# A change to a kernel

A Trainium2 kernel in raw Bass. Each change is traced through the code before it is run; then its result is given, and at the end why.

## The inputs

From the reference program:

~~~python
kernel_name = 'mk_decoder_preln_d1_seqx_r4_6cbac6'
~~~

The reference program's inputs, by name, type and shape:

~~~text
x: float32 [4, 512, 256]
ctx_1024: float32 [4, 1601, 256]
mask_BxSxS2_bk1: bool [4, 512, 1601]
L0_attn_W_in: float32 [1024, 256]
L0_attn_W_conv: float32 [512, 1, 4]
L0_attn_b_conv: float32 [512]
L0_attn_W_x: float32 [32, 512]
L0_attn_W_dt: float32 [512, 512]
L0_attn_b_dt: float32 [512]
L0_attn_W_out: float32 [256, 512]
L0_attn_A_log: float32 [512, 16]
L0_attn_D: float32 [512]
L0_xattn_Wq: float32 [256, 256]
L0_xattn_bq: float32 [256]
L0_xattn_Wk: float32 [256, 256]
L0_xattn_bk: float32 [256]
L0_xattn_Wv: float32 [256, 256]
L0_xattn_bv: float32 [256]
L0_xattn_Wo: float32 [256, 256]
L0_xattn_bo: float32 [256]
L0_ffn_Wg: float32 [8, 256]
L0_ffn_W1: float32 [8, 704, 256]
L0_ffn_W2: float32 [8, 704, 256]
L0_ffn_W3: float32 [8, 256, 704]
~~~

## The kernel

This version passes the check below. Parts that the changes do not touch are left out, as marked.

~~~python
from contextlib import ExitStack
import concourse.bass as bass
from concourse import mybir
F32 = mybir.dt.float32
F32R = mybir.dt.float32r
I32 = mybir.dt.int32
U32 = mybir.dt.uint32
U8 = mybir.dt.uint8
ACT = mybir.ActivationFunctionType
ALU = mybir.AluOpType
AX_X = mybir.AxisListType.X
P = 128
EPS = 1e-5
MASKED = -1000000000.0
HEAVY = 2.0 ** 70
NEG_HUGE = -3.0e38
def at(i, n=1):
    return bass.ds(i, n)
def wait(eng, sem, value):
    if isinstance(value, int) and value <= 0:
        return
    eng.wait_ge(sem, value)
def decoder_kernel(nc, io, dims):
    B, S, D, S2, DI, NST, TAPS, E, HF = dims
    KD = D // P
    KI = DI // P
    T = S // P
    G = B * T
    KC = -(-S2 // P)
    S2_LAST = S2 - (KC - 1) * P
    CH = -(-S2 // 4)
    CHUNKS = [(c * CH, min(S2, (c + 1) * CH)) for c in range(4)]
    KH = -(-HF // P)
    H_LAST = HF - (KH - 1) * P
    HH = HF // 2
    NT = (2 * B * S + E * (P - 1)) // P
    ffn_sorted = nc.dram_tensor("ffn_sorted", [NT * P, D], F32).ap()
    xn3_dram = nc.dram_tensor("xn3_dram", [G * P, D], F32).ap()
    b_dram = nc.dram_tensor("b_dram", [B, NST * S], F32).ap()
    top = ExitStack()
    with top:
        def sem(name):
            return top.enter_context(nc.semaphore(name))
        def buf(ctx, name, shape, dt=F32):
            return ctx.enter_context(nc.sbuf_tensor(name, shape, dt))
        x_all = buf(top, "x_all", [P, G, D])
        ident = buf(top, "ident", [P, P])
        scores = buf(top, "scores", [P, G, E])
        mixer_phase(nc, io, dims, locals(), sem, buf)
        routed_ffn_phase(nc, io, dims, locals(), sem, buf)
STEADY = {
    "warm": {},
# ... lines 53 to 72 left out
FILL = {
# ... lines 74 to 80 left out
FIRST = {
# ... lines 82 to 90 left out
LAST = {
# ... lines 92 to 108 left out
DRAIN = {
# ... lines 110 to 123 left out
def mixer_phase(nc, io, dims, env, sem, buf):
    B, S, D, S2, DI, NST, TAPS, E, HF = dims
    KD, KI, T, KC = env["KD"], env["KI"], env["T"], env["KC"]
# ... lines 127 to 129 left out
    STEPS = KI * NST
    NPT = -(-KC // 4)
    NAV = -(-KC // 2)
    NB = 4
    HS = 8
    DS = 2
    QCH = len(CHUNKS)
    with ExitStack() as ctx:
        def sb(name, shape, dt=F32):
            return buf(ctx, name, shape, dt)
        def ps(name):
            return ctx.enter_context(nc.psum_tensor(name, [P, 512], F32))
# ... lines 142 to 193 left out
        CONV_BANKS = (pm[1], pm[0], pm[1], pm[0])
        RES_BANKS = (pm[1], pm[0], pm[1], pm[0])
        DT_BANKS = (pm[1], pm[0], pm[0], pm[0])
        xn_m = sim[:, 1, 0:T * D].rearrange("p (t d) -> p t d", t=T)
        XN = (xn_m, xn, xn)
        x_ld, xr_ld, wi_ld, w_ld, wa_ld, b_st, b_ld, ctx_ld, mask_ld, tok_st, res_st = (
            sem(n) for n in ("x_ld", "xr_ld", "wi_ld", "w_ld", "wa_ld", "b_st", "b_ld", "ctx_ld", "mask_ld", "tok_st", "res_st"))
        zero_ok, id_zero, id_ok, ones_ok, eps_ok, a_exp, a_ok, bias_b, setup_mm, setup_ok = (
            sem(n) for n in ("zero_ok", "id_zero", "id_ok", "ones_ok", "eps_ok", "a_exp", "a_ok", "bias_b", "setup_mm", "setup_ok"))
        ip_mm, res_mm, res_ev, conv_step, silu_ok, b_mm, b_ev, res_ok, dt_mm, sp_step, pos_ok, dt_ok, dtx_ok, tap_ok = (
            sem(n) for n in ("ip_mm", "res_mm", "res_ev", "conv_step", "silu_ok", "b_mm", "b_ev", "res_ok", "dt_mm", "sp_step",
                             "pos_ok", "dt_ok", "dtx_ok", "tap_ok"))
        da_ok, u_ok, scan_ok, sum_ok, yT_ok, back_mm, y_ok, yg_ok, op_mm, x1_ok = (
            sem(n) for n in ("da_ok", "u_ok", "scan_ok", "sum_ok", "yT_ok", "back_mm", "y_ok", "yg_ok", "op_mm", "x1_ok"))
        q_mm, q_ok, c_mm, c_ok, s_mm, fill_ok, pick_ok, nmax_ok, exp_ok, rinv_ok = (
            sem(n) for n in ("q_mm", "q_ok", "c_mm", "c_ok", "s_mm", "fill_ok", "pick_ok",
                             "nmax_ok", "exp_ok", "rinv_ok"))
        pt_mm, pt_ok, av_mm, av_ok, o_mm, xc_ok, x2_ok, r_mm, r_ok = (
            sem(n) for n in ("pt_mm", "pt_ok", "av_mm", "av_ok", "o_mm", "xc_ok", "x2_ok", "r_mm", "r_ok"))
        pair_ok = [sem(f"pair_ok{b}") for b in range(B)]
        LN = [{k: sem(f"ln{i}_{k}") for k in ("stat", "mv", "log", "r0", "newton", "xn", "tr", "xT")}
              for i in range(3)]
        XNT = (xnT_m, xnT_a, xnT_a)
        LN_BANKS = (pm, pa, pa)
        def rows(b, t):
            return x_all[:, b * T + t, :]
        def of_row(t, b, j):
            return t[:, (b % 2) * KI + j, :]
        def ln_statistics(dve, i, b):
            s, (stat, mv, log, r, tmp, shift) = LN[i], ln_buf[i]
            for t in range(T):
                nc.vector.bn_stats(stat[:, t, :], rows(b, t)).then_inc(s["stat"], 1)
            dve.wait_ge(s["stat"], b * T + T)
            for t in range(T):
                nc.vector.bn_aggr(mv[:, t, :], stat[:, t, :]).then_inc(s["mv"], 1)
        def ln_root(act, i, b):
            s, (stat, mv, log, r, tmp, shift) = LN[i], ln_buf[i]
            if i == 0 and b == 0:
                act.wait_ge(eps_ok, 1)
            act.wait_ge(s["mv"], b * T + T)
            nc.scalar.activation(log[:], mv[:, :, 1], ACT.Ln, bias=eps[:]).then_inc(s["log"], 1)
            act.wait_ge(s["log"], b + 1)
            nc.scalar.activation(r[:], log[:], ACT.Exp, scale=-0.5).then_inc(s["r0"], 1)
        def refined(i, b):
            return b * 5 - (2 if i == 0 and b > 0 else 0)
# ... lines 239 to 253 left out
        def ln_normalise(act, i, b):
            s, (stat, mv, log, r, tmp, shift) = LN[i], ln_buf[i]
            act.wait_ge(s["newton"], refined(i, b) + 5)
            for t in range(T):
                nc.scalar.activation(XN[i][:, t, :], rows(b, t), ACT.Identity, bias=shift[:, t:t + 1],
                                     scale=r[:, t:t + 1]).then_inc(s["xn"], 1)
        def ln_normalise_here(dve, i, b):
            s, (stat, mv, log, r, tmp, shift) = LN[i], ln_buf[i]
            dve.wait_ge(s["newton"], refined(i, b) + 3)
            for t in range(T):
                nc.vector.tensor_scalar(XN[i][:, t, :], rows(b, t), mv[:, t, 0:1], r[:, t:t + 1],
                                        ALU.subtract, ALU.mult).then_inc(s["xn"], 1)
        def ln_transpose(pe, i, b, k):
            for t in range(T):
                pe.wait_ge(LN[i]["xn"], b * T + t + 1)
                last = nc.tensor.transpose(LN_BANKS[i][k][:, t * P:(t + 1) * P], XN[i][:, t, k * P:(k + 1) * P], ident[:])
            last.then_inc(LN[i]["tr"], 1)
        def ln_evacuate(act, i, b):
            for k in range(KD):
                act.wait_ge(LN[i]["tr"], b * KD + k + 1)
                nc.scalar.copy(XNT[i][:, k, :], LN_BANKS[i][k][:]).then_inc(LN[i]["xT"], 1)
        with nc.Block() as block:
# ... lines 276 to 295 left out
                def context(b):
                    wait(sp, av_mm, b * T)
                    wait(sp, s_mm, b * QCH * T)
                    wait(sp, ctx_ld, b * 48)
                    full = (KC - 1) * P
                    sp.dma_start(ctx_t[:], io["ctxT"][b].rearrange("(k p) s -> p k s", p=P)).then_inc(ctx_ld, 16)
                    sp.dma_start(ctx_n[:, 0:KC - 1, :], io["ctx"][b, 0:full, :].rearrange(
                        "(c p) d -> p c d", p=P)).then_inc(ctx_ld, 16)
                    sp.dma_start(ctx_n[0:S2_LAST, KC - 1, :], io["ctx"][b, full:S2, :]).then_inc(ctx_ld, 16)
                def load_mask(b, q):
                    wait(sp, fill_ok, b * T + q - 1)
                    wait(sp, mask_ld, 16 * (b * T + q))
                    sp.dma_start(mask[:, q % 2, 0:S2], io["mask"][b, q * P:(q + 1) * P, :]).then_inc(mask_ld, 16)
                def store_b(b):
                    sp.wait_ge(b_ev, b + 1)
                    sp.dma_start(b_dram[b].rearrange("(n s) -> n s", n=NST), b_row).then_inc(b_st, 16)
                def load_b(b, c):
                    sp.wait_ge(b_st, 16 * (b + 1))
                    n = NST // NB
                    wait(sp, u_ok, b * STEPS - NST + n * (c + 1))
                    wait(sp, b_ld, 16 * (b * NB + c))
                    sp.dma_start(b_all[:, c * n:(c + 1) * n, :], b_dram[at(b), c * n * S:(c + 1) * n * S].to_broadcast(
                        (P, n * S)).rearrange("p (n s) -> p n s", n=n)).then_inc(b_ld, 16)
                def store_tokens(b):
                    for t in range(T):
                        sp.wait_ge(LN[2]["xn"], b * T + t + 1)
                        sp.dma_start(xn3_dram[at(b * S + t * P, P), :], xn[:, t, :]).then_inc(tok_st, 16)
# ... lines 323 to 367 left out
                def times_x(b, j):
                    pool.wait_ge(dt_ok, b * KI + j + 1)
                    wait(pool, yg_ok, b * KI + j - 1)
                    nc.gpsimd.tensor_tensor(dtx[:, j % 2, :], dt_[:, j % 2, :], of_row(xs, b, j), ALU.mult).then_inc(dtx_ok, 1)
                def add_pair(b, i):
                    pool.wait_ge(scan_ok, b * STEPS + i + 1)
                    nc.gpsimd.tensor_tensor(h[:, i % HS, :], h[:, i % HS, :], h[:, (i - 1) % HS, :], ALU.add).then_inc(pair_ok[b], 1)
# ... lines 375 to 417 left out
                def exp_and_ln():
                    nc.scalar.preload_act_table_set("natural_log_exp_and_others")
                exp_and_ln()
                def softplus(b, j):
                    act.wait_ge(dt_mm, b * KI + j + 1)
                    wait(act, dt_ok, b * KI + j)
                    if j == 0:
                        act.wait_ge(b_st, 16 * (b + 1))
                    z, e, n = DT_BANKS[j], dt_[:, j % 2, :], 3 * (b * KI + j)
                    nc.scalar.activation(e, z[:], ACT.Abs, bias=b_dt[:, j:j + 1]).then_inc(sp_step, 1)
                    nc.scalar.activation(sp_pos[:], z[:], ACT.Relu, bias=b_dt[:, j:j + 1]).then_inc(pos_ok, 1)
                    act.wait_ge(sp_step, n + 1)
                    nc.scalar.activation(e, e, ACT.Exp, scale=-1.0).then_inc(sp_step, 1)
                    act.wait_ge(sp_step, n + 2)
                    nc.scalar.activation(e, e, ACT.Ln, bias=1.0).then_inc(sp_step, 1)
                def copy_sums(b, j):
                    act.wait_ge(sum_ok, b * STEPS + NST * (j + 1))
                    nc.scalar.copy(dtx[:, j % 2, :], ysum[:]).then_inc(yT_ok, 1)
                def silus(m):
                    act.wait_ge(conv_step, (TAPS - 1) * (m * KI + KI))
                    for j in range(KI):
                        nc.scalar.activation(of_row(xs, m, j), of_row(xs, m, j), ACT.Silu).then_inc(silu_ok, 1)
                    act.wait_ge(res_ev, m * KI + KI)
                    for j in range(KI):
                        nc.scalar.activation(of_row(gate, m, j), of_row(gate, m, j), ACT.Silu).then_inc(res_ok, 1)
                    exp_and_ln()
# ... lines 444 to 550 left out
                def set_up_biases():
                    dve.wait_ge(ones_ok, 1)
                    dve.wait_ge(wa_ld, 16 * 9)
                    for k in range(KD):
                        nc.vector.tensor_scalar(bk_b[:, k, :], ones, b_qkv[:, 1, k:k + 1], None, ALU.mult).then_inc(bias_b, 1)
                        nc.vector.tensor_scalar(bv_b[:, k, :], ones, b_qkv[:, 2, k:k + 1], None, ALU.mult).then_inc(bias_b, 1)
# ... lines 557 to 569 left out
                def convolve(m, j):
                    x_ps, n = CONV_BANKS[j], (TAPS - 1) * (m * KI + j)
                    if isinstance(m, int) and m == 0:
                        dve.wait_ge(wi_ld, 48)
                    dve.wait_ge(tap_ok, m * KI + j + 1)
                    for s in range(1, TAPS):
                        if s > 1:
                            dve.wait_ge(conv_step, n + s - 1)
                        tail = of_row(xs, m, j)[:, s:S]
                        nc.vector.scalar_tensor_tensor(
                            out=tail, in0=x_ps[:, 0:S - s], scalar=w_conv[:, j, TAPS - 1 - s:TAPS - s],
                            in1=tail, op0=ALU.mult, op1=ALU.add).then_inc(conv_step, 1)
                def add_softplus(b, j):
                    dve.wait_ge(pos_ok, b * KI + j + 1)
                    dve.wait_ge(sp_step, 3 * (b * KI + j + 1))
                    nc.vector.tensor_tensor(dt_[:, j % 2, :], sp_pos[:], dt_[:, j % 2, :], ALU.add).then_inc(dt_ok, 1)
                def read_out(b, j):
                    dve.wait_ge(back_mm, b * KI + j + 1)
                    nc.vector.scalar_tensor_tensor(out=dtx[:, j % 2, :], in0=of_row(xs, b, j), scalar=d_skip[:, j:j + 1],
                                                   in1=ysum[:], op0=ALU.mult, op1=ALU.add).then_inc(y_ok, 1)
                    dve.wait_ge(y_ok, b * KI + j + 1)
                    if isinstance(b, int) and b == 0 and j == 0:
                        dve.wait_ge(res_st, 16)
                        dve.wait_ge(res_st, 16)
                    dve.wait_ge(res_ok, b * KI + j + 1)
                    nc.vector.tensor_tensor(yg[:, j, :], dtx[:, j % 2, :], of_row(gate, b, j), ALU.mult).then_inc(yg_ok, 1)
                def pick(a, q, c):
                    lo, hi = CHUNKS[c]
                    if c == 0:
                        dve.wait_ge(fill_ok, a * T + q + 1)
                    dve.wait_ge(s_mm, a * QCH * T + QCH * q + c + 1)
                    wait(dve, pick_ok, a * QCH * T + QCH * q + c)
                    nc.vector.tensor_tensor_reduce(
                        out=sim[:, q % 2, lo:hi], in0=pa[c % 2][:, 0:hi - lo], in1=sim[:, q % 2, lo:hi], scale=1.0,
                        scalar=run_max[:, q % 2, c - 1:c] if c else NEG_HUGE, op0=ALU.add, op1=ALU.max,
                        accum_out=run_max[:, q % 2, c:c + 1]).then_inc(pick_ok, 1)
                def maximum(a, q):
                    dve.wait_ge(pick_ok, a * QCH * T + QCH * (q + 1))
                    nc.vector.tensor_scalar(row_max[:, q:q + 1], run_max[:, q % 2, QCH - 1:QCH], -1.0, None,
                                            ALU.mult).then_inc(nmax_ok, 1)
# ... lines 610 to 701 left out
            def _(pe):
# ... lines 703 to 723 left out
                def keep_warm(count, bank):
                    for _ in range(count):
                        nc.tensor.transpose(bank[:, 0:P], ident[:], ident[:])
                def project_in(m, j, k, bank, done):
                    last = nc.tensor.matmul(bank[:], w_in[:, k, j * P:(j + 1) * P], xnT_m[:, k, :],
                                            start=k == 0, stop=k == KD - 1)
                    if k == KD - 1:
                        last.then_inc(done, 1)
                def project_dt(b, j, k):
                    last = nc.tensor.matmul(DT_BANKS[j][:], w_dt[:, k, j * P:(j + 1) * P], of_row(xs, b, k),
                                            start=k == 0, stop=k == KI - 1)
                    if k == KI - 1:
                        last.then_inc(dt_mm, 1)
# ... lines 737 to 753 left out
                def turn_sums(b, j):
                    pe.wait_ge(yT_ok, b * KI + j + 1)
                    for t in range(T):
                        last = nc.tensor.transpose(ysum[:, t * P:(t + 1) * P], dtx[:, j % 2, t * P:(t + 1) * P], ident[:])
                    last.then_inc(back_mm, 1)
# ... lines 759 to 934 left out
                        if i == when["router"][t]:
                            if t == 0:
                                pe.wait_ge(LN[2]["xT"], a * KD + KD)
                            for k in range(KD):
                                last = nc.tensor.matmul(pv[:, t * E:(t + 1) * E], xnT_a[:, k, t * P:(t + 1) * P],
                                                        w_g[:, k, :], start=k == 0, stop=k == KD - 1)
                            if t == T - 1:
                                last.then_inc(r_mm, 1)
                def body(b, scan, inp, att_, when):
                    for i in range(STEPS):
                        if not scan and not att_ and i == 0:
                            pe.wait_ge(id_ok, 1)
                        keep_warm(when["warm"].get(i, 0), pm[1] if att_ else da[0])
                        if scan or att_ and i < NST:
                            sum_states(b, i, scan, att_, when)
                        if att_:
                            attention(b - 1, i, scan, inp, when)
                        if scan:
                            mamba_rest(b, i, inp, att_, when)
                        if inp:
                            mamba_in(b, i, scan, att_, when)
                body(-1, False, True, False, FILL)
                body(0, True, True, False, FIRST)
                for b in range(1, B - 1):
                    body(b, True, True, True, STEADY)
                body(B - 1, True, False, True, LAST)
                body(B, False, False, True, DRAIN)
def routed_ffn_phase(nc, io, dims, env, sem, buf):
    B, S, D, S2, DI, NST, TAPS, E, HF = dims
    KD, G, KH, H_LAST, HH, NT = (env[k] for k in ("KD", "G", "KH", "H_LAST", "HH", "NT"))
    x_all, ident, scores = env["x_all"], env["ident"], env["scores"]
    ffn_sorted, xn3_dram = env["ffn_sorted"], env["xn3_dram"]
    NGU = KD * HF
    NW = 2 * NGU + KH * D
    PARTS = ((0, 2 * NGU), (2 * NGU, NW))
    COLS = NT + NT % 2
    LOOP = NT + 2
    WLD = 16 * 5
    with ExitStack() as ctx:
        def sb(name, shape, dt=F32):
            return buf(ctx, name, shape, dt)
        w_raw = sb("w_raw", [P, 2, NW])
        w_hi = sb("w_hi", [P, 2 * NW], F32R)
        w_lo = sb("w_lo", [P, 2 * NW], F32R)
        tok_in = sb("tok_in", [P, 2, D])
        tok = sb("tok", [P, NT, D])
        tokT_hi = sb("tokT_hi", [P, 2, KD * P], F32R)
        tokT_lo = sb("tokT_lo", [P, 2, KD * P], F32R)
        act_ = sb("act_", [P, HF])
        hid = sb("hid", [P, 2, KH * P])
        hidT_hi = sb("hidT_hi", [P, KH, P], F32R)
        hidT_lo = sb("hidT_lo", [P, KH, P], F32R)
        y_sb = sb("y_sb", [P, 2, D])
        tri = sb("tri", [P, P])
        ones = sb("ones2", [P, P])
        iot = sb("iot", [P, P], I32)
        iot_f = sb("iot_f", [P, P])
        num = sb("num", [P, G], I32)
        num_f = sb("num_f", [P, G])
        q_i = sb("q_i", [P, 2, G], I32)
        q_f = sb("q_f", [P, 2, G])
        r_f = sb("r_f", [P, 2, G])
        tok_id = sb("tok_id", [P, NT], U32)
        rev = sb("rev", [P, E])
        tile_id = sb("tile_id", [1, LOOP])
        w_top = sb("w_top", [P, 2, G])
        first = sb("first", [P, 2, G])
        w_low = sb("w_low", [P, 2, G])
        w_part = sb("w_part", [P, 2, G])
        eq = sb("eq", [P, G, E])
        oh = sb("oh", [P, 2, G, E])
        rest = sb("rest", [P, G, E])
        km = sb("km", [P, G])
        both = sb("both", [P, G, E])
        tot = sb("tot", [P, E, G])
        seg = sb("seg", [P, E, G])
        inc = sb("inc", [P, E, G])
        slot = sb("slot", [P, G, E])
        pos_f = sb("pos_f", [P, 2, G])
        pos = sb("pos", [P, 2, G], U32)
        cnt_i = sb("cnt_i", [P, E], I32)
        cnt_f = sb("cnt_f", [P, E])
        tiles = sb("tiles", [P, E])
        tend = sb("tend", [P, E])
        ge = sb("ge", [1, LOOP, E])
        tile_e = sb("tile_e", [1, LOOP])
        tile_expert = sb("tile_expert", [1, LOOP], I32)
        y_one = sb("y_one", [P, G, D])
        y_two = tok[:, 0:G, :]
        place_row = w_lo[:, NW:NW + 2 * G * P].rearrange("p (k g m) -> p k g m", k=2, g=G)
        place_tile = w_lo[:, 0:2 * G * COLS].rearrange("p (k g t) -> p k g t", k=2, g=G)
        hot_tile = tok[:].rearrange("p i d -> p (i d)")[:, 0:2 * G * COLS].rearrange("p (k g t) -> p k g t", k=2, g=G)
        tile_end = sb("tile_end", [1, E + 4], I32)
        silu_scrap = sb("silu_scrap", [P, 1])
        pool_scrap2 = sb("pool_scrap2", [P, 16])
        def ps(name, n=512):
            return ctx.enter_context(nc.psum_tensor(name, [P, n], F32))
        ps_g = [ps("ps_g0"), ps("ps_g1")]
        ps_u = [ps("ps_u0"), ps("ps_u1")]
        ps_x, ps_h0, ps_h1, ps_y = ps("ps_x"), ps("ps_h0"), ps("ps_h1"), ps("ps_y")
        iota_ok, tri_zero, tri_ok, one_ok = (sem(n) for n in ("iota_ok", "tri_zero", "tri_ok", "one_ok"))
        step, mask_ok, rank_mm, pos_ok2, tab_ok = (sem(n) for n in ("step", "mask_ok", "rank_mm", "pos_ok2", "tab_ok"))
        tile_hot, row_hot, id_mm, id_ok = (sem(n) for n in ("tile_hot", "row_hot", "id_mm", "tok_id_ok"))
        out_st = sem("out_st")
        first_ld, wts_ld = ([sem(f"{n}{p}") for p in range(2)] for n in ("first_ld", "wts_ld"))
        hi_ok, w_ok = sem("hi_ok"), sem("w_ok")
        tile_ld, y_st = ([sem(f"{n}{p}") for p in range(2)] for n in ("tile_ld", "y_st"))
        PAIRS = 4
        tok_ld = [sem(f"tok_ld{n}") for n in range(PAIRS)]
        AHEAD = 4
        def so_far(i, p):
            return i * 8 + 16 - 8 * p
        x_mm, xT_hi, xT_lo, gu_mm, silu2_ok, hid_ok, h_mm, hT_hi, hT_lo, y_mm, y_ok2 = (
            sem(n) for n in ("x_mm", "xT_hi", "xT_lo", "gu_mm", "silu2_ok", "hid_ok", "h_mm", "hT_hi", "hT_lo", "y_mm",
                             "y_ok2"))
        low_ld, up_ld, comb = sem("low_ld"), [sem(f"up_ld{g}") for g in range(G // 2)], sem("comb")
        low_in = sem("low_in")
        def load_expert(eng, e, p, done):
            w, full, last = w_raw[:, p, :], (KH - 1) * P, NW - D
            for n, src in enumerate((io["w1T"], io["w2T"])):
                eng.dma_start(w[:, n * NGU:(n + 1) * NGU].rearrange("p (k h) -> p k h", k=KD),
                              src[at(e)].rearrange("a (k p) h -> p (a k) h", p=P)).then_inc(done, 16)
            eng.dma_start(w[:, 2 * NGU:last].rearrange("p (c d) -> p c d", d=D),
                          io["w3T"][at(e), 0:full, :].rearrange("a (c p) d -> p (a c) d", p=P)).then_inc(done, 16)
            for half in range(2):
                eng.dma_start(w[half * H_LAST:(half + 1) * H_LAST, last:NW],
                              io["w3T"][at(e), full:HF, :].rearrange("a p d -> p (a d)")).then_inc(done, 16)
        def gathered(i):
            return 32 * (i // (2 * PAIRS) + 1) - (16 if i == NT - 1 and NT % 2 else 0)
        def reload(eng, e, p, done):
            eng.wait_ge(w_ok, 2 * e + 2)
            load_expert(eng, e + 2, p, done)
        with nc.Block() as block:
            @block.sync
            def _(sp):
                load_expert(sp, 0, 0, first_ld[0])
                load_expert(sp, 1, 1, first_ld[1])
                def load(i, q):
                    come = gathered(i) if isinstance(i, int) else (i - q) * (16 // PAIRS) + 32
                    sp.wait_ge(tok_ld[q // 2], come)
                    sp.dma_start(tok_in[:, q % 2, :], tok[:, at(i), :].rearrange("p a d -> p (a d)")
                                 ).then_inc(tile_ld[q % 2], 16)
                def store(i, p):
                    sp.wait_ge(y_ok2, i + 1)
                    sp.dma_start(ffn_sorted[at(i * P, P), :], y_sb[:, p, :]).then_inc(y_st[p], 16)
                GROUP = 2 * PAIRS
                LAST = (NT - AHEAD) // GROUP * GROUP
                reload(sp, 0, 0, first_ld[0])
                for i in range(2):
                    load(i + AHEAD, (i + AHEAD) % GROUP)
                reload(sp, 1, 1, first_ld[1])
                def store_and_load(i, q):
                    store(i, q % 2)
                    load(i + AHEAD, (q + AHEAD) % GROUP)
                for i in range(2):
                    store(i, i)
                for i in range(2, GROUP):
                    store_and_load(i, i)
                with sp.Fori(1, LAST // GROUP) as j:
                    for q in range(GROUP):
                        store_and_load(GROUP * j + q, q)
                for i in range(LAST, NT - AHEAD):
                    store_and_load(i, i % GROUP)
                for i in range(NT - AHEAD, NT):
                    store(i, i % 2)
                out = io["out"].rearrange("(g p) d -> p g d", p=P)
                for g in range(0, G, 2):
                    sp.wait_ge(comb, g + 2)
                    sp.dma_start(out[:, g:g + 2, :], x_all[:, g:g + 2, :]).then_inc(out_st, 16)
                sp.wait_ge(out_st, 16 * (G // 2))
            @block.gpsimd
            def _(pool):
                nc.gpsimd.iota(iot[:], pattern=[[1, P]], base=0, channel_multiplier=0).then_inc(iota_ok, 1)
                nc.gpsimd.iota(num[:], pattern=[[P, G]], base=0, channel_multiplier=1).then_inc(iota_ok, 1)
                nc.gpsimd.memset(tri[:], 1.0).then_inc(tri_zero, 1)
                nc.gpsimd.memset(ones[:], 1.0).then_inc(one_ok, 1)
                nc.gpsimd.memset(seg[:], 1.0).then_inc(one_ok, 1)
                pool.wait_ge(one_ok, 2)
                nc.gpsimd.memset(seg[:, :, 0:1], 0.0).then_inc(one_ok, 1)
                pool.wait_ge(tri_zero, 1)
                nc.gpsimd.affine_select(out=tri[:], in_=tri[:], compare_op=ALU.is_gt, fill=0.0, base=0,
                                        pattern=[[1, P]], channel_multiplier=-1).then_inc(tri_ok, 1)
                def split(e, p):
                    for n, (lo, hi) in enumerate(PARTS):
                        nc.gpsimd.tensor_copy(w_hi[:, p * NW + lo:p * NW + hi], w_raw[:, p, lo:hi]).then_inc(hi_ok, 1)
                        pool.wait_ge(hi_ok, 2 * e + n + 1)
                        take_wait()
                        nc.gpsimd.tensor_tensor(w_lo[:, p * NW + lo:p * NW + hi], w_raw[:, p, lo:hi],
                                                w_hi[:, p * NW + lo:p * NW + hi].bitcast(F32), ALU.subtract).then_inc(w_ok, 1)
                taken = [0]
                def take_wait():
                    k = taken[0] % 16
                    nc.gpsimd.tensor_tensor(pool_scrap2[:, k:k + 1], ident[:, 0:1], ident[:, 0:1], ALU.mult)
                    taken[0] += 1
                def next_expert(e, p, loaded, count):
                    last_tile = pool.value_load(tile_end[0:1, at(e - 2)], min_val=1, max_val=NT)
                    pool.wait_ge(y_mm, last_tile)
                    take_wait()
                    pool.wait_ge(loaded, count)
                    take_wait()
                    split(e, p)
                pool.wait_ge(id_ok, 1)
                for i in range(NT):
                    if i % 2 == 0 and i >= 2 * PAIRS:
                        pool.wait_ge(tok_ld[i // 2 % PAIRS], gathered(i - 2 * PAIRS))
                    pool.indirect_dma_start(tok[:, i, :], None, xn3_dram,
                                            bass.IndirectOffsetOnAxis(ap=tok_id[:, i:i + 1], axis=0)
                                            ).then_inc(tok_ld[i // 2 % PAIRS], 16)
                pool.wait_ge(tab_ok, 1)
                for p in range(2):
                    next_expert(2 + p, p, first_ld[p], 2 * WLD)
                    reload(pool, 2 + p, p, wts_ld[p])
                with pool.Fori(2, E // 2 - 1) as j:
                    for p in range(2):
                        next_expert(2 * j + p, p, wts_ld[p], WLD * (j - 1))
                        reload(pool, 2 * j + p, p, wts_ld[p])
                for p in range(2):
                    next_expert(E - 2 + p, p, wts_ld[p], WLD * (E // 2 - 2))
                def fetch(y, k, done):
                    for g in range(G):
                        pool.indirect_dma_start(y[:, g, :], None, ffn_sorted,
                                                bass.IndirectOffsetOnAxis(ap=pos[:, k, g:g + 1], axis=0)).then_inc(done(g), 16)
                def stored(n):
                    for p in range(2):
                        stores = pool.value_load(tile_end[0:1, E + 2 * p + n:E + 2 * p + n + 1], min_val=1, max_val=NT)
                        pool.wait_ge(y_st[p], stores * 16)
                        take_wait()
                pool.wait_ge(pos_ok2, 1)
                stored(0)
                fetch(y_one, 0, lambda g: low_ld)
                stored(1)
                fetch(y_two, 1, lambda g: up_ld[g // 2])
            @block.scalar
            def _(act):
                def round_tokens(i, p):
                    act.wait_ge(x_mm, i + 1)
                    wait(act, gu_mm, 2 * (i - 1))
                    nc.scalar.copy(tokT_hi[:, p, :], ps_x[:, 0:KD * P]).then_inc(xT_hi, 1)
                def silu(i):
                    for c in range(2):
                        act.wait_ge(gu_mm, 2 * i + c + 1)
                        wait(act, hid_ok, 2 * (i - 1) + c + 1)
                        nc.scalar.activation(act_[:, c * HH:(c + 1) * HH], ps_g[c][:, 0:HH], ACT.Silu).then_inc(silu2_ok, 1)
                def round_hidden(i):
                    act.wait_ge(h_mm, 2 * i + 2)
                    wait(act, y_mm, i)
                    nc.scalar.copy(hidT_hi[:, 0:4, :], ps_h0[:].rearrange("p (c m) -> p c m", c=4)).then_inc(hT_hi, 1)
                    nc.scalar.copy(hidT_hi[:, 4:KH, :], ps_h1[:, 0:(KH - 4) * P].rearrange("p (c m) -> p c m", m=P)
                                   ).then_inc(hT_hi, 1)
                for p in range(2):
                    act.wait_ge(first_ld[p], WLD)
                    for lo, hi in PARTS:
                        nc.scalar.copy(w_hi[:, p * NW + lo:p * NW + hi], w_raw[:, p, lo:hi]).then_inc(hi_ok, 1)
                nc.scalar.activation(silu_scrap[:], ident[:, 0:1], ACT.Silu)
                round_tokens(0, 0)
                round_tokens(1, 1)
                silu(0)
                def pair(i):
                    for k in range(2):
                        round_hidden(i + k - 1)
                        round_tokens(i + k + 1, k)
                        silu(i + k)
                pair(1)
                with act.Fori(3, NT - 2, 2) as i:
                    pair(i)
                round_hidden(NT - 3)
                round_tokens(NT - 1, 0)
                silu(NT - 2)
                round_hidden(NT - 2)
                silu(NT - 1)
                round_hidden(NT - 1)
            @block.vector
            def _(dve):
                count = [0]
                def chain(ins):
                    ins.then_inc(step, 1)
                    count[0] += 1
                    dve.wait_ge(step, count[0])
                def over_e(t):
                    return t.unsqueeze(2).to_broadcast([P, G, E])
                def over_g(t):
                    return t.unsqueeze(1).to_broadcast([P, G, E])
                dve.wait_ge(iota_ok, 2)
                chain(nc.vector.tensor_copy(num_f[:], num[:]))
                chain(nc.vector.tensor_copy(iot_f[:], iot[:]))
                chain(nc.vector.tensor_copy(cnt_f[:], iot[:, 0:E]))
                chain(nc.vector.tensor_scalar(rev[:], cnt_f[:], -1.0, float(E), ALU.mult, ALU.add))
                chain(nc.vector.tensor_copy(tile_id[:], iot[0:1, 0:LOOP]))
                chain(nc.vector.tensor_copy(rest[:], scores[:]))
                for k in range(2):
                    chain(nc.vector.reduce_max(w_top[:, k, :], rest[:], AX_X))
                    chain(nc.vector.tensor_tensor(eq[:], rest[:], over_e(w_top[:, k, :]), ALU.is_equal))
                    chain(nc.vector.tensor_tensor(eq[:], eq[:], over_g(rev[:]), ALU.mult))
                    chain(nc.vector.reduce_max(km[:], eq[:], AX_X))
                    chain(nc.vector.tensor_tensor(oh[:, k, :, :], eq[:], over_e(km[:]), ALU.is_equal))
                    if k == 0:
                        chain(nc.vector.scalar_tensor_tensor(out=rest[:], in0=oh[:, 0, :, :], scalar=NEG_HUGE, in1=rest[:],
                                                             op0=ALU.mult, op1=ALU.add))
                nc.vector.tensor_tensor(both[:], oh[:, 0, :, :], oh[:, 1, :, :], ALU.add).then_inc(mask_ok, 1)
                dve.wait_ge(rank_mm, 1)
                dve.wait_ge(one_ok, 3)
                chain(nc.vector.tensor_copy(tot[:], ps_u[0][:, 0:G * E].rearrange("p (g e) -> p e g", e=E)))
                flat = "p e g -> p (e g)"
                chain(nc.vector.tensor_tensor_scan(inc[:].rearrange(flat), seg[:].rearrange(flat), tot[:].rearrange(flat),
                                                   0.0, ALU.mult, ALU.add))
                chain(nc.vector.tensor_tensor(tot[:], inc[:], tot[:], ALU.subtract))
                chain(nc.vector.tensor_tensor(slot[:], ps_g[0][:, 0:G * E].rearrange("p (g e) -> p g e", e=E),
                                              tot[:].rearrange("p e g -> p g e"), ALU.add))
                chain(nc.vector.tensor_copy(cnt_f[:], inc[:, :, G - 1]))
                chain(nc.vector.tensor_scalar(cnt_f[:], cnt_f[:], float(P - 1), float(P), ALU.add, ALU.max))
                chain(nc.vector.tensor_copy(cnt_i[:], cnt_f[:]))
                chain(nc.vector.tensor_scalar(cnt_i[:], cnt_i[:], P.bit_length() - 1, None, ALU.arith_shift_right))
                chain(nc.vector.tensor_copy(tiles[:], cnt_i[:]))
                chain(nc.vector.tensor_tensor_scan(tend[:], ones[:, 0:E], tiles[:], 0.0, ALU.mult, ALU.add))
                chain(nc.vector.tensor_tensor(tiles[:], tend[:], tiles[:], ALU.subtract))
                chain(nc.vector.tensor_scalar(tiles[:], tiles[:], float(P), None, ALU.mult))
                chain(nc.vector.tensor_tensor(slot[:], slot[:], over_g(tiles[:]), ALU.add))
                for k in range(2):
                    chain(nc.vector.tensor_tensor(eq[:], oh[:, k, :, :], slot[:], ALU.mult))
                    chain(nc.vector.reduce_sum(pos_f[:, k, :], eq[:], AX_X))
                chain(nc.vector.tensor_tensor(first[:, 0, :], pos_f[:, 0, :], pos_f[:, 1, :], ALU.is_lt))
                chain(nc.vector.tensor_scalar(first[:, 1, :], first[:, 0, :], -1.0, 1.0, ALU.mult, ALU.add))
                chain(nc.vector.tensor_tensor(w_part[:, 0, :], pos_f[:, 0, :], pos_f[:, 1, :], ALU.min))
                chain(nc.vector.tensor_tensor(pos_f[:, 1, :], pos_f[:, 0, :], pos_f[:, 1, :], ALU.max))
                chain(nc.vector.tensor_copy(pos_f[:, 0, :], w_part[:, 0, :]))
                nc.vector.tensor_copy(pos[:], pos_f[:]).then_inc(pos_ok2, 1)
                chain(nc.vector.tensor_copy(q_i[:], pos_f[:]))
                chain(nc.vector.tensor_scalar(q_i[:], q_i[:], P.bit_length() - 1, None, ALU.arith_shift_right))
                chain(nc.vector.tensor_copy(q_f[:], q_i[:]))
                chain(nc.vector.scalar_tensor_tensor(out=r_f[:], in0=q_f[:], scalar=float(-P), in1=pos_f[:],
                                                     op0=ALU.mult, op1=ALU.add))
                for k in range(2):
                    hot = [P, G, COLS]
                    chain(nc.vector.tensor_tensor(hot_tile[:, k], iot_f[:, 0:COLS].unsqueeze(1).to_broadcast(hot),
                                                  q_f[:, k, :].unsqueeze(2).to_broadcast(hot), ALU.is_equal))
                    nc.vector.tensor_tensor(place_tile[:, k, :, :], hot_tile[:, k],
                                            num_f[:].unsqueeze(2).to_broadcast(hot), ALU.mult).then_inc(tile_hot, 1)
                    for g in range(0, G, G // 2):
                        hot_r = [P, G // 2, P]
                        nc.vector.tensor_tensor(place_row[:, k, g:g + G // 2, :], iot_f[:].unsqueeze(1).to_broadcast(hot_r),
                                                r_f[:, k, g:g + G // 2].unsqueeze(2).to_broadcast(hot_r), ALU.is_equal
                                                ).then_inc(row_hot, 1)
                for k in range(2):
                    chain(nc.vector.tensor_tensor(w_part[:, 0, :], w_top[:, 0, :], first[:, k, :], ALU.mult))
                    chain(nc.vector.tensor_tensor(w_part[:, 1, :], w_top[:, 1, :], first[:, 1 - k, :], ALU.mult))
                    chain(nc.vector.tensor_tensor(w_low[:, k, :], w_part[:, 0, :], w_part[:, 1, :], ALU.add))
                dve.wait_ge(id_mm, 1)
                nc.vector.tensor_copy(tok_id[:], ps_y[:, 0:NT]).then_inc(id_ok, 1)
                shape = [1, LOOP, E]
                chain(nc.vector.tensor_tensor(ge[:], tile_id[:].unsqueeze(2).to_broadcast(shape),
                                              tend[0:1, :].unsqueeze(1).to_broadcast(shape), ALU.is_ge))
                chain(nc.vector.reduce_sum(tile_e[:], ge[:], AX_X))
                chain(nc.vector.tensor_scalar(tile_e[:], tile_e[:], float(E - 1), None, ALU.min))
                chain(nc.vector.tensor_copy(tile_end[:, 0:E], tend[0:1, :]))
                chain(nc.vector.tensor_scalar(tile_end[:, E:E + 2], tend[0:1, E - 2:E], 1.0, None, ALU.add))
                chain(nc.vector.tensor_copy(tile_end[:, E + 2:E + 4], tend[0:1, E - 2:E]))
                chain(nc.vector.tensor_scalar(tile_end[:, E:E + 4], tile_end[:, E:E + 4], 1, None, ALU.arith_shift_right))
                nc.vector.tensor_copy(tile_expert[:], tile_e[:]).then_inc(tab_ok, 1)
                def multiply(i, p):
                    for c in range(2):
                        dve.wait_ge(silu2_ok, 2 * i + c + 1)
                        wait(dve, h_mm, 2 * (i - 1))
                        if c == 1:
                            nc.vector.tensor_tensor(hid[:, p, HF:KH * P], act_[:, HF - H_LAST:HF],
                                                    ps_u[c][:, HH - H_LAST:HH], ALU.mult)
                        nc.vector.tensor_tensor(hid[:, p, c * HH:(c + 1) * HH], act_[:, c * HH:(c + 1) * HH],
                                                ps_u[c][:, 0:HH], ALU.mult).then_inc(hid_ok, 1)
                def rest_of_tokens(i, p):
                    dve.wait_ge(xT_hi, i + 1)
                    wait(dve, gu_mm, 2 * (i - 1))
                    nc.vector.tensor_tensor(tokT_lo[:, p, :], ps_x[:, 0:KD * P], tokT_hi[:, p, :].bitcast(F32),
                                            ALU.subtract).then_inc(xT_lo, 1)
                def rest_of_hidden(i):
                    wait(dve, y_mm, i)
                    dve.wait_ge(hT_hi, 2 * i + 1)
                    for c, n, bank in ((0, 4, ps_h0), (4, KH - 5, ps_h1)):
                        if c:
                            dve.wait_ge(hT_hi, 2 * i + 2)
                        nc.vector.tensor_tensor(hidT_lo[:, c:c + n, :], bank[:, 0:n * P].rearrange("p (c m) -> p c m", m=P),
                                                hidT_hi[:, c:c + n, :].bitcast(F32), ALU.subtract).then_inc(hT_lo, 1)
                    low_half = hidT_hi[H_LAST:P, KH - 1, :]
                    nc.vector.tensor_tensor(low_half, ps_h1[H_LAST:P, (KH - 5) * P:(KH - 4) * P], low_half.bitcast(F32),
                                            ALU.subtract).then_inc(hT_lo, 1)
                def evacuate(i, p):
                    dve.wait_ge(y_mm, i + 1)
                    wait(dve, y_st[p], so_far(i - 2, p))
                    nc.vector.tensor_copy(y_sb[:, p, :], ps_y[:, 0:D]).then_inc(y_ok2, 1)
                def split_rest(e):
                    for n, (lo, hi) in enumerate(PARTS):
                        dve.wait_ge(hi_ok, 2 * e + n + 1)
                        nc.vector.tensor_tensor(w_lo[:, e * NW + lo:e * NW + hi], w_raw[:, e, lo:hi],
                                                w_hi[:, e * NW + lo:e * NW + hi].bitcast(F32), ALU.subtract).then_inc(w_ok, 1)
                split_rest(0)
                rest_of_tokens(0, 0)
                rest_of_tokens(1, 1)
                multiply(0, 0)
                split_rest(1)
                def pair(i):
                    for k in range(2):
                        rest_of_hidden(i + k - 1)
                        rest_of_tokens(i + k + 1, k)
                        multiply(i + k, 1 - k)
                        evacuate(i + k - 1, k)
                def add_lower(first, last):
                    dve.wait_ge(low_ld, 16 * G)
                    for g in range(first, last):
                        nc.vector.scalar_tensor_tensor(out=x_all[:, g, :], in0=y_one[:, g, :], scalar=w_low[:, 0, g:g + 1],
                                                       in1=x_all[:, g, :], op0=ALU.mult, op1=ALU.add).then_inc(low_in, 1)
                pair(1)
                with dve.Fori(3, NT - 2, 2) as i:
                    pair(i)
                rest_of_hidden(NT - 3)
                rest_of_tokens(NT - 1, 0)
                add_lower(0, 3)
                multiply(NT - 2, 1)
                evacuate(NT - 3, 0)
                add_lower(3, 6)
                rest_of_hidden(NT - 2)
                add_lower(6, 9)
                multiply(NT - 1, 0)
                evacuate(NT - 2, 1)
                add_lower(9, 13)
                rest_of_hidden(NT - 1)
                add_lower(13, G)
                evacuate(NT - 1, 0)
                for g in range(G):
                    dve.wait_ge(low_in, g + 1)
                    dve.wait_ge(up_ld[g // 2], 32)
                    nc.vector.scalar_tensor_tensor(out=x_all[:, g, :], in0=y_two[:, g, :], scalar=w_low[:, 1, g:g + 1],
                                                   in1=x_all[:, g, :], op0=ALU.mult, op1=ALU.add).then_inc(comb, 1)
            @block.tensor
            def _(pe):
                def keep_warm(count):
                    for _ in range(count):
                        nc.tensor.transpose(ps_g[1][:, 0:P], ident[:], ident[:])
                keep_warm(60)
                pe.wait_ge(mask_ok, 1)
                pe.wait_ge(tri_ok, 1)
                pe.wait_ge(one_ok, 3)
                flat = "p g e -> p (g e)"
                nc.tensor.matmul(ps_g[0][:, 0:G * E], tri[:], both[:].rearrange(flat), start=True, stop=True)
                nc.tensor.matmul(ps_u[0][:, 0:G * E], ones[:], both[:].rearrange(flat), start=True, stop=True).then_inc(rank_mm, 1)
                keep_warm(84)
                for k in range(2):
                    pe.wait_ge(tile_hot, k + 1)
                    for g in range(G):
                        if g % (G // 2) == 0:
                            pe.wait_ge(row_hot, 2 * k + g // (G // 2) + 1)
                        last = nc.tensor.matmul(ps_y[:, 0:COLS], place_row[:, k, g, :], place_tile[:, k, g, :],
                                                start=k == 0 and g == 0, stop=k == 1 and g == G - 1)
                last.then_inc(id_mm, 1)
                keep_warm(44)
                pe.wait_ge(tab_ok, 1)
                def expert(i):
                    return pe.value_load(tile_expert[0:1, at(i)], min_val=0, max_val=E - 1)
                def transpose_tokens(i, p):
                    if isinstance(i, int) and i < AHEAD:
                        pe.wait_ge(tok_ld[i // 2 % PAIRS], gathered(i))
                        x = tok[:, i, :]
                    else:
                        pe.wait_ge(tile_ld[p], so_far(i - AHEAD, p))
                        x = tok_in[:, p, :]
                    wait(pe, xT_lo, i)
                    for k in range(KD):
                        last = nc.tensor.transpose(ps_x[:, k * P:(k + 1) * P], x[:, k * P:(k + 1) * P], ident[:])
                    last.then_inc(x_mm, 1)
                def gate_up(i, p, e):
                    pe.wait_ge(w_ok, 2 * e + 1)
                    pe.wait_ge(xT_lo, i + 1)
                    parts = ((tokT_hi, w_hi), (tokT_hi, w_lo), (tokT_lo, w_hi))
                    for c in range(2):
                        wait(pe, hid_ok, 2 * (i - 1) + c + 1)
                        for out, first in ((ps_g[c], c * HH), (ps_u[c], NGU + c * HH)):
                            for k in range(KD):
                                for n, (x, w) in enumerate(parts):
                                    last = nc.tensor.matmul(out[:, 0:HH], x[:, p, k * P:(k + 1) * P],
                                                            w[:, at(e % 2 * NW + (first + k * HF), HH)],
                                                            start=k == 0 and n == 0, stop=k == KD - 1 and n == 2)
                        last.then_inc(gu_mm, 1)
                def transpose_hidden(i, p):
                    pe.wait_ge(hid_ok, 2 * i + 2)
                    wait(pe, hT_lo, 3 * i)
                    for c in range(4):
                        last = nc.tensor.transpose(ps_h0[:, c * P:(c + 1) * P], hid[:, p, c * P:(c + 1) * P], ident[:])
                    last.then_inc(h_mm, 1)
                    for c in range(4, KH):
                        last = nc.tensor.transpose(ps_h1[:, (c - 4) * P:(c - 3) * P], hid[:, p, c * P:(c + 1) * P], ident[:])
                    last.then_inc(h_mm, 1)
                def down(i):
                    e = expert(i)
                    pe.wait_ge(w_ok, 2 * e + 2)
                    wait(pe, y_ok2, i)
                    pe.wait_ge(hT_lo, 3 * i + 3)
                    parts = ((hidT_hi, w_hi), (hidT_hi, w_lo), (hidT_lo, w_hi))
                    for c in range(KH):
                        for n, (x, w) in enumerate(parts if c < KH - 1 else parts[0:2]):
                            last = nc.tensor.matmul(ps_y[:, 0:D], x[:, c, :],
                                                    w[:, at(e % 2 * NW + (2 * NGU + c * D), D)],
                                                    start=c == 0 and n == 0, stop=c == KH - 1 and n == 1)
                    last.then_inc(y_mm, 1)
                transpose_tokens(0, 0)
                transpose_tokens(1, 1)
                gate_up(0, 0, expert(0))
                def pair(i):
                    for k in range(2):
                        e = expert(i + k)
                        transpose_hidden(i + k - 1, k)
                        transpose_tokens(i + k + 1, k)
                        gate_up(i + k, 1 - k, e)
                        down(i + k - 1)
                pair(1)
                with pe.Fori(3, NT - 2, 2) as i:
                    pair(i)
                transpose_hidden(NT - 3, 0)
                transpose_tokens(NT - 1, 0)
# ... lines 1450 to 1456 left out
def kernel(x, ctx_1024, mask_BxSxS2_bk1, L0_attn_W_in, L0_attn_W_conv, L0_attn_b_conv, L0_attn_W_x, L0_attn_W_dt,
# ... lines 1458 to 1462 left out
    def lay(a, *axes):
        a = np.asarray(a)
        return np.ascontiguousarray(a.transpose(axes) if axes else a)
    def columns(a):
        return lay(np.asarray(a).reshape(-1, P), 1, 0)
    B, S, D = x.shape
    S2 = ctx_1024.shape[1]
    DI, NST = L0_attn_A_log.shape
    TAPS = L0_attn_W_conv.shape[2]
    E, HF, _ = L0_ffn_W1.shape
# ... lines 1473 to 1495 left out
    io = {k: nc.dram_tensor(f"in_{k}", a.shape, mybir.dt.from_np(a.dtype), kind="ExternalInput").ap()
          for k, a in arrays.items()}
    io["out"] = nc.dram_tensor("out", [B * S, D], F32, kind="ExternalOutput").ap()
# ... lines 1499 to 1502 left out
~~~

## The check

Each version is built for the chip and then run in the instruction-level simulator with its race detector on. The run must end, and the outputs must be finite and agree with the reference within bounds. A version can fail by a data race, a semaphore race, a deadlock, NaN or inf, wrong values, a read of memory that it has not written, or a refusal by the build. The simulator fills memory that was never written with NaN and refuses most reads of bytes that still belong to an earlier tile.

## Change 1, to the kernel above

~~~diff
--- before.py
+++ after.py
@@ -1042,6 +1042,7 @@
         PAIRS = 4
         tok_ld = [sem(f"tok_ld{n}") for n in range(PAIRS)]
         AHEAD = 4
+        UNDER_WAY = 4
         def so_far(i, p):
             return i * 8 + 16 - 8 * p
         x_mm, xT_hi, xT_lo, gu_mm, silu2_ok, hid_ok, h_mm, hT_hi, hT_lo, y_mm, y_ok2 = (
@@ -1135,8 +1136,8 @@
                     split(e, p)
                 pool.wait_ge(id_ok, 1)
                 for i in range(NT):
-                    if i % 2 == 0 and i >= 2 * PAIRS:
-                        pool.wait_ge(tok_ld[i // 2 % PAIRS], gathered(i - 2 * PAIRS))
+                    if i % 2 == 0 and i >= UNDER_WAY:
+                        pool.wait_ge(tok_ld[(i - UNDER_WAY) // 2 % PAIRS], gathered(i - UNDER_WAY))
                     pool.indirect_dma_start(tok[:, i, :], None, xn3_dram,
                                             bass.IndirectOffsetOnAxis(ap=tok_id[:, i:i + 1], axis=0)
                                             ).then_inc(tok_ld[i // 2 % PAIRS], 16)
@@ -1150,8 +1151,10 @@
                         reload(pool, 2 * j + p, p, wts_ld[p])
                 for p in range(2):
                     next_expert(E - 2 + p, p, wts_ld[p], WLD * (E // 2 - 2))
-                def fetch(y, k, done):
+                def fetch(y, k, done, done_before):
                     for g in range(G):
+                        if g % 2 == 0 and g >= UNDER_WAY:
+                            done_before(g - UNDER_WAY)
                         pool.indirect_dma_start(y[:, g, :], None, ffn_sorted,
                                                 bass.IndirectOffsetOnAxis(ap=pos[:, k, g:g + 1], axis=0)).then_inc(done(g), 16)
                 def stored(n):
@@ -1161,9 +1164,9 @@
                         take_wait()
                 pool.wait_ge(pos_ok2, 1)
                 stored(0)
-                fetch(y_one, 0, lambda g: low_ld)
+                fetch(y_one, 0, lambda g: low_ld, lambda g: pool.wait_ge(low_ld, 16 * (g + 2)))
                 stored(1)
-                fetch(y_two, 1, lambda g: up_ld[g // 2])
+                fetch(y_two, 1, lambda g: up_ld[g // 2], lambda g: pool.wait_ge(up_ld[g // 2], 32))
             @block.scalar
             def _(act):
                 def round_tokens(i, p):
~~~

### Trace

1. The diff, hunk by hunk.
 - Constant: `UNDER_WAY = 4` is added beside `AHEAD = 4`. No memory is touched.
 - Token gather loop on the pool queue: the guard becomes `i >= UNDER_WAY`, and the wait becomes `tok_ld[(i - UNDER_WAY) // 2 % PAIRS]` against `gathered(i - UNDER_WAY)`. It touches the four `tok_ld` semaphores.
 - `fetch` gains `done_before`, called at even `g >= 4` with `g - 4`. The DMAs, their `y[:, g, :]` destinations and `pos[:, k, g:g + 1]` offsets are unchanged.
 - Call sites: the first waits on `low_ld` for `16 * (g + 2)`; the second waits on `up_ld[g // 2]` for 32.

2. Names and operands. `UNDER_WAY` is defined in `routed_ffn_phase` before the pool block, so both closures see it. `pool`, `low_ld` and `up_ld` exist in that scope. No buffer is added and no operand of a DMA changes, so legality and space stay as they were.

3. How large is G? `up_ld` has `G // 2` members, and `add_lower(13, G)` follows ranges to 13, so G exceeds 13; `fetch` therefore reaches g = 4 and beyond. Every new wait executes.

4. Token gathers, first trips. i = 0, 1 add 16 each to `tok_ld[0]`; i = 2, 3 to `tok_ld[1]`. At i = 4 the wait is `tok_ld[0]` for `gathered(0)` = 32*(0 + 1) = 32. Can anything other than DMAs 0 and 1 supply that 32? The next gather on `tok_ld[0]` is i = 8, later on the same queue, so the total possible then is exactly 32. Both gathers must be complete. At i = 6, `tok_ld[1]` for `gathered(2)` = 32 is likewise exact.

5. Token gathers, middle. The old wait protected reuse of a semaphore: i = 8 waited on `tok_ld[0]` for 32. The new i = 8 waits on `tok_ld[2]` for `gathered(4)` = 32. Is `tok_ld[0]` reused unsafely at i = 8? The pool queue already saw `tok_ld[0]` at 32 at i = 4, before it could issue i = 8. At i = 12 the wait is `tok_ld[0]` for `gathered(8)` = 64, and its increments so far are i = 0, 1, 8, 9 = 64. Exact again; the reuse at i = 16 comes after it.

6. Token gathers, end. The odd correction in `gathered` applies only to i = NT - 1. The new argument is i - 4, at most NT - 5, so the correction never enters. For an even i both i - 4 and i - 3 were issued before, so 32 per pair is reachable. The gathers read `xn3_dram` and need no consumer to move, so no cycle appears. The other waiters on these semaphores, `load` on sync and `transpose_tokens` on tensor, keep their values; the set of increments below each value is the same as with the old guard, since reuse of a semaphore is still ordered behind its full previous count.

7. Second fetch. g = 0, 1 add to `up_ld[0]`, g = 2, 3 to `up_ld[1]`. At g = 4, `done_before(0)` waits `up_ld[0]` for 32: exactly the two DMAs of that pair, which nothing else increments. At g = 6 it waits `up_ld[1]` for 32. With G = 16, the last call, g = 14, takes `done_before(10)`, `up_ld[5]` for 32. Each is a full total, so no mixture is possible. The vector queue's `up_ld[g // 2]` waits for 32 are unaffected.

8. First fetch. All its DMAs increment one semaphore: `lambda g: low_ld`. g = 0, 1, 2, 3 are issued with no wait between them, so `low_ld` may climb to 64. At g = 4 the wait is `low_ld` for 16*(0 + 2) = 32. Which increments make that 32? The intention is DMAs 0 and 1 in full.

9. Does one issuing queue make those the first 32? The Trainium skill, on DMA, states that each of up to 16 engines posts its own +1 as it finishes, that engines are not ordered among one another, and that an early share of a later DMA can fill the count of an earlier one when two in flight share a semaphore. For instance, eight engines' shares from each of the four gathers give 8*4 = 32 while none of the four is complete. The pool issue order therefore does not settle the contributors.

10. Could some earlier wait have drained g = 2 and 3, or limited the count? Between g = 0 and g = 4 the loop contains only the indirect DMAs. `stored(0)` precedes all of them and waits on `y_st`, not on these gathers. So nothing closes the question: the value 32 can be met by different increments out of a possible 64.

11. Middle and last trips repeat it. At g = 6 the wait is for 16*(2 + 2) = 64 after issuing g = 0..5, a possible 96. At g = 14, with G = 16, it is 16*(10 + 2) = 192 after g = 0..13, a possible 224. Each partial wait is ambiguous by up to two gathers. The vector queue's `dve.wait_ge(low_ld, 16 * G)` is the full total and remains unambiguous.

12. Does the ambiguity harm data? Gather g writes its own `y_one[:, g, :]`, and `add_lower` reads only after the full total. Early passage merely issues a further gather to another row slice. So values stay right, no overlap arises, and each DMA eventually completes, so no hang follows. The fault is in the semaphore alone.

13. `y_two` aliases `tok[:, 0:G, :]`. Do the new waits loosen its protection? `stored(1)` still stands before the second fetch, and waits were only added between gathers. The overwrite is no earlier than before.

14. Weighing. The `tok_ld` and `up_ld` throttles meet exact pair totals. The `low_ld` throttle waits on a partial value of a semaphore with four gathers outstanding, and different increments can meet it. That ambiguity is present in the code on every schedule, first at g = 4 of `fetch(y_one, ...)`. The forecast is a semaphore race reported on `low_ld`, with finite and correct values behind it; the remaining doubt is whether the detector credits gathers from one pool queue with an order.

Verdict before the run: it fails with a semaphore race (chance of passing: 12 in 100).

### Result

The version failed with a semaphore race.

~~~text
SemaphoreRace: Pool (I-7773) waits for semaphore $231 low_ld >= 32, which can be met by Pool (I-7761) (incremented it to 16), Pool (I-7764) (incremented it to 32) and also by Pool (I-7767) (incremented it to 48), Pool (I-7770) (incremented it to 64): on hardware the wait may pass after either.
~~~

## Trying a fix

Step 8 found this fault. Pool I-7773 follows the throttle's first wait, `low_ld` >= 32. I-7761 and I-7764 are gathers 0 and 1, which it means; I-7767 and I-7770 are gathers 2 and 3, which can meet it too. Alternate pairs need separate semaphores.

~~~diff
--- before.py
+++ after.py
@@ -1049,5 +1049,6 @@
             sem(n) for n in ("x_mm", "xT_hi", "xT_lo", "gu_mm", "silu2_ok", "hid_ok", "h_mm", "hT_hi", "hT_lo", "y_mm",
                              "y_ok2"))
-        low_ld, up_ld, comb = sem("low_ld"), [sem(f"up_ld{g}") for g in range(G // 2)], sem("comb")
+        low_ld = [sem(f"low_ld{n}") for n in range(2)]
+        up_ld, comb = [sem(f"up_ld{g}") for g in range(G // 2)], sem("comb")
         low_in = sem("low_in")
         def load_expert(eng, e, p, done):
@@ -1165,5 +1166,6 @@
                 pool.wait_ge(pos_ok2, 1)
                 stored(0)
-                fetch(y_one, 0, lambda g: low_ld, lambda g: pool.wait_ge(low_ld, 16 * (g + 2)))
+                fetch(y_one, 0, lambda g: low_ld[g // 2 % 2],
+                      lambda g: pool.wait_ge(low_ld[g // 2 % 2], 32 * (g // 4 + 1)))
                 stored(1)
                 fetch(y_two, 1, lambda g: up_ld[g // 2], lambda g: pool.wait_ge(up_ld[g // 2], 32))
@@ -1340,5 +1342,6 @@
                         evacuate(i + k - 1, k)
                 def add_lower(first, last):
-                    dve.wait_ge(low_ld, 16 * G)
+                    for n in range(2):
+                        dve.wait_ge(low_ld[n], 8 * G)
                     for g in range(first, last):
                         nc.vector.scalar_tensor_tensor(out=x_all[:, g, :], in0=y_one[:, g, :], scalar=w_low[:, 0, g:g + 1],
~~~

At g = 4 only gathers 0 and 1 have raised `low_ld[0]`, so 32 is exact; at g = 8 its 64 counts 0, 1, 4 and 5, and reuse always follows that wait. Four gathers stay under way. The vector waits take both full totals, 8 * G each, provided that G is a multiple of 4. One semaphore more is needed, which should fit. The exact `tok_ld` and `up_ld` waits stay; a hidden fault is the small remaining risk. Chance of passing: 91 in 100.

The patched version passed the check.

The run confirms the cure in the simulator (the patched version was not run on a chip). The throttle now admits no new pair until the pair two before it has landed, so all of the change is kept. The passing run also bears out the forecast's condition that `G` is a multiple of 4, since otherwise `low_ld[1]` would never reach `8 * G`. The cost is one more semaphore, which fits. No other printed place needs mending.

## Why change 1 failed

The deciding rule is the Trainium skill's on DMA: a semaphore counts engines that finish independently, so a later DMA in flight can fill an earlier one's count. Before the change these lines were safe because `low_ld` was awaited only for `16 * G`, the total of every gather.

On a chip (not run) the throttle could pass early. Each gather writes its own `y_one[:, g, :]`, and the failing version's `add_lower` still waits for `16 * G`, so the data would be right: only the checker objects.

The trace in hindsight. Steps 8 to 10 decided it, and they hold. The counts of steps 5 and 11 recount correctly. The result settles step 14's doubt: at this wait the detector gives the increments of these four gathers on `low_ld`, issued from one Pool queue, no order. It reports the g = 4 wait only, so the later ambiguous waits of step 11 rest on the code. The G = 16 of steps 7 and 11 follows from the printed `T = S // P` and `G = B * T` with x of [4, 512, 256]; the fault needs only g = 4. The trace named no second fault, and the patched version's pass shows none hidden behind the first.

To carry over. When a change adds a throttle that waits on a DMA semaphore, add up every increment that can already be outstanding at that wait. If the awaited value is below that total, later DMAs can meet it, even from one queue, unless they are issued only after the DMAs that the wait counts have landed.
